# A change to a kernel

A Trainium2 kernel in raw Bass. Each change is traced through the code before it is run; then its result is given, and at the end why.

## The inputs

The reference program's inputs, by name, type and shape:

~~~text
L0_attn_x: float32 [2, 2048, 256]
L0_attn_ln1_w: float32 [256]
L0_attn_ln1_b: float32 [256]
L0_attn_q_w: float32 [64, 256]
L0_attn_q_b: float32 [64]
L0_attn_k_w: float32 [64, 256]
L0_attn_k_b: float32 [64]
L0_attn_v_w: float32 [256, 256]
L0_attn_v_b: float32 [256]
L0_attn_o_w: float32 [256, 256]
L0_attn_o_b: float32 [256]
L0_attn_ln2_w: float32 [256]
L0_attn_ln2_b: float32 [256]
L0_attn_f1_w: float32 [1024, 256]
L0_attn_f1_b: float32 [1024]
L0_attn_f2_w: float32 [256, 1024]
L0_attn_f2_b: float32 [256]
L0_ffn_gate_w: float32 [8, 256]
L0_ffn_w1: float32 [8, 1024, 256]
L0_ffn_b1: float32 [8, 1024]
L0_ffn_w2: float32 [8, 256, 1024]
L0_ffn_b2: float32 [8, 256]
L0_c: float32 [2, 256]
L0_wmod: float32 [256, 1536]
~~~

## The kernel

This version passes the check below. Parts that the changes do not touch are left out, as marked.

~~~python
from contextlib import ExitStack
import numpy as np
import concourse.bass as bass
from concourse import mybir
F32 = mybir.dt.float32
F32R = mybir.dt.float32r
BF16 = mybir.dt.bfloat16
I32 = mybir.dt.int32
U32 = mybir.dt.uint32
ALU = mybir.AluOpType
ACT = mybir.ActivationFunctionType
AX_X = mybir.AxisListType.X
P = 128
# ... lines 14 to 19 left out
def adaln_moe_program(nc, x, c, wmod, wqk, qk_b, ln1_w, ln1_b, v_w, v_b, o_w, o_b, ln2_w, ln2_b,
                      f1, f1_b, f2, f2_b, gate, w1, b1, w2, b2, out):
    B, N, D = x.shape
    KD = D // P
    H = f1.shape[-1]
# ... lines 25 to 27 left out
    TT = 2
    NT = B * TT
    GB = TT * P
    GW = NT * P
    NG = N // GB
    NF = wqk.shape[-1] // 2
    DV = D + 2
# ... lines 35 to 40 left out
    with ExitStack() as ctx:
        def sb(name, shape, dt=F32):
            return ctx.enter_context(nc.sbuf_tensor(name, shape, dt))
# ... lines 44 to 63 left out
        raw_up = sb("raw_up", [P, KD, H])
        raw_down = sb("raw_down", [P, MH, D])
        gate_sb = sb("gate_sb", [P, KD, E])
        mod = sb("mod", [P, B, 6, D])
        SA, CA, GA, SB_, CB, GATE_B = range(6)
        b2_all = mod[:, :, 0:4, :]
        ob_bc = sb("ob_bc", [P, D])
        f2b_bc = sb("f2b_bc", [P, D])
        bvo_bc = sb("bvo_bc", [P, D])
        gb_bc = sb("gb_bc", [P, 2, D])
        vec = sb("vec", [P, 16])
        LN1W, LN1B, LN2W, LN2B, VB = (slice(KD * n, KD * n + KD) for n in range(5))
        qkb = sb("qkb", [P, 3])
        f1b = sb("f1b", [P, MH])
        b1_all = sb("b1_all", [P, E, MH])
        b1_cur = sb("b1_cur", [P, MH])
# ... lines 80 to 86 stand in the diff
        slot_base = sb("slot_base", [P, E])
        neg_half = sb("neg_half", [P, NT])
        xa = sb("xa", [P, NT, D])
        hob = sb("hob", [P, NT, D])
        xn1 = sb("xn1", [P, NT, D])
        xt1_hi, xt1_lo = (sb(f"xt1_{s}", [P, KD, GW], F32R) for s in ("hi", "lo"))
# ... lines 93 to 105 stand in the diff
        h2 = sb("h2", [P, NT, D])
        xn2 = sb("xn2", [P, NT, D])
        res = sb("res", [P, NT, D])
        x2 = sb("x2", [P, NT, D])
        h3 = sb("h3", [P, NT, ROW])
        act_hi = sb_marked("act_hi", [P, MH, GW], F32R)
        act_lo = sb_marked("act_lo", [P, MH, GW], F32R)
        RING = 4
        gelu_ring = raw_down[:, :, :].rearrange("p (r m) d -> p r (m d)", r=RING)
        stats = sb("stats", [P, NT, 6])
        mv = [sb(f"mv{n}", [P, NT, 2]) for n in range(4)]
        neg_mean = [sb(f"neg_mean{n}", [P, NT]) for n in range(4)]
        shift = [sb(f"shift{n}", [P, NT]) for n in range(4)]
        ve = [sb(f"ve{n}", [P, NT]) for n in range(4)]
        rstd = [sb(f"rstd{n}", [P, NT]) for n in range(4)]
# ... lines 121 to 159 left out
        first_down = sb_over("first_down", [P, MH, D], "elu")
        xr = sb_over("xr", [P, NT, D], "down_lo")
        u = xn1
        v_raw = x2[:, 0:2, :]
        o_raw = x2[:, 2:4, :]
        wqk_raw = res[:, 0, :].rearrange("p (k n) -> p k n", k=KD)
        wvo_raw = hob[:, 0:2, :]
        rep = sb_over("rep", [P, 8, P], "xt2_hi")
        cvec = sb("cvec", [P, KD, B])
        csig = sb("csig", [P, KD, B])
        TP = [bank("tp0"), bank("tp1")]
        AT = [bank("at0"), bank("at1"), bank("at2")]
        FF = [bank("ff0"), bank("ff1")]
        YP = bank("yp")
# ... lines 174 to 180 stand in the diff
        s = {}
        def S(name):
            if name not in s:
                s[name] = sem(name)
            return s[name]
        for name in """ld_c ld_mod ld_mod_rest ld_vec ld_attn ld_ffn ld_first ld_rows consts mod_w mod_c silu_e silu_rep mod_mm mod_copied mod_ready
                prep_vec wvo_mm wvo_raw_ready wprep ffn_bias ffn_bias_mm bias_ready first_hi first_set pool_step dve_step
                x_loaded xr_loaded x2_stored scattered scattered_too
# ... lines 189 to 195 stand in the diff
                passed ve_a_ready ve_1_ready ve_2_ready ve_b_ready shift_1_ready shift_2_ready""".split():
            S(name)
        WHOLE = slice(0, NT)
        HALVES = [(NG - 1 + b, slice(TT * b, TT * b + TT)) for b in range(B)]
        half_rows_bank = [TP, FF]
        half_bank = [AT[1], AT[2]]
        NORM_A, NORM_1, NORM_2, NORM_B = range(4)
        VE = ["ve_a_ready", "ve_1_ready", "ve_2_ready", "ve_b_ready"]
        SHIFTED = {NORM_1: "shift_1_ready", NORM_2: "shift_2_ready"}
        NORMED = {NORM_1: "xn1_ready", NORM_2: "xn2_ready"}
        SCALED = {NORM_A: "rstd_a_ready", NORM_B: "rstd_b_ready"}
        APPLIED = {NORM_A: "h_ready", NORM_B: "h3_ready"}
        def alone(eng):
            eng.sem_inc(s["passed"], 1)
        def group_of(src, b, g):
            return src.rearrange("b (g t p) d -> b g p t d", t=TT, p=P)[b, g]
# ... lines 212 to 223 left out
        def other(both, e, parts=slice(None)):
# ... lines 225 to 235 left out
        def _(sp):
# ... lines 237 to 239 left out
            for b in range(B):
                sp.dma_start(xa[:, TT * b:TT * b + TT, :], group_of(x, b, 0)).then_inc(s["x_loaded"], 16)
# ... lines 242 to 249 left out
            sp.dma_start(raw_up[:], f1.rearrange("(k p) n -> p k n", p=P)).then_inc(s["ld_ffn"], 16)
# ... lines 251 to 256 left out
            def load_x(n):
                sp.wait_ge(s["xn1_ready"], n * B)
                sp.wait_ge(s["hob_ready"], n)
                for b in range(B):
                    sp.dma_start(xa[:, TT * b:TT * b + TT, :], group_of(x, b, n)).then_inc(s["x_loaded"], 16)
            def load_residual(a):
                sp.wait_ge(s["x2_ready"], a * B)
                for b in range(B):
                    sp.dma_start(xr[:, TT * b:TT * b + TT, :], group_of(x, b, a)).then_inc(s["xr_loaded"], 16)
            def load_last_residual():
                sp.wait_ge(s["xn1_ready"], NG * B)
                sp.wait_ge(s["hob_ready"], NG)
                for b in range(B):
                    sp.dma_start(xa[:, TT * b:TT * b + TT, :], group_of(x, b, NG - 1)).then_inc(s["xr_last"], 16)
            def store_x2(f):
                sp.wait_ge(s["x2_ready"], f * B + B)
                for b in range(B):
                    sp.dma_start(group_of(out, b, f), x2[:, TT * b:TT * b + TT, :]).then_inc(s["x2_stored"], 16)
            load_x(1)
            sp.wait_ge(s["wprep"], 4)
            load_residual(0)
            sp.wait_ge(s["pads_ready"], 3)
            for e in range(E):
                sp.dma_start(slots[e * CAP:e * CAP + TWO * P, :].rearrange("(s p) r -> p s r", p=P), pad_rows[:]) \
                    .then_inc(s["prefilled"], 16)
            load_x(2)
            store_x2(0)
            load_residual(1)
            with sp.Fori(2, NG - 1) as i:
                load_x(i + 1)
                store_x2(i - 1)
# ... lines 288 to 294 stand in the diff
            sp.wait_ge(s["h3_ready"], NG + 1)
            sp.wait_ge(s["res_ready"], NG)
            for e in range(E):
                sp.dma_start(b2_all[:, e // 4, e % 4, :], b2[e].partition_broadcast(P)).then_inc(s["b2_loaded"], 16)
            sp.wait_ge(s["table_ready"], 1)
            sp.wait_ge(s["pads_ready"], 3)
            for e in range(E // 2):
                pad(sp, e)
            sp.wait_ge(s["padded"], 16 * E)
            sp.wait_ge(s["scattered"], 32 * NT * NG - 32 * TT)
            sp.wait_ge(s["scattered_too"], 32 * TT)
            sp.wait_ge(s["x2_stored"], 16 * B * NG)
            def load_rows(e, u, width, i):
                sp.wait_ge(s["rt_done"], u)
                alone(sp)
# ... lines 310 to 328 left out
        def _(pe):
            def product(dst, lhs, rhs, chunks):
                last = None
                for k in range(chunks):
                    lh, ll = lhs(k)
                    rh, rl = rhs(k)
                    pe.matmul(dst, lh, rh, start=(k == 0), stop=False)
                    pe.matmul(dst, lh, rl, start=False, stop=False)
                    last = pe.matmul(dst, ll, rh, start=False, stop=(k == chunks - 1))
# ... lines 338 to 356 left out
            for k in range(KD):
                last = pe.matmul(YP[:, D:D + 1], wqk_raw[:, k, :], vec[:, LN1B.start + k:LN1B.start + k + 1],
# ... lines 359 to 361 left out
            for k in range(KD):
                pe.matmul(YP[:, 0:D], rep[:, 4 + k, :], wvo_raw[:, k, :], start=(k == 0), stop=False)
            for k in range(KD):
                last = pe.matmul(YP[:, 0:D], rep[:, 6 + k, :], o_raw[:, k, :], start=False, stop=(k == KD - 1))
# ... lines 366 to 370 left out
            def ffn_bias():
                pe.wait_ge(s["ld_ffn"], 16 * 6)
                for m in range(MH):
                    for k in range(KD):
                        last = pe.matmul(YP[:, F1B.start + m:F1B.start + m + 1], raw_up[:, k, P * m:P * m + P],
# ... lines 376 to 382 left out
            def t1(a, first=False):
# ... lines 384 to 386 left out
                else:
                    pe.wait_ge(s["h2_ready"], a)
                    pe.wait_ge(s["state_ready"], a)
                transpose_group(xn1, TP, "t1_done")
            def t2(f):
                pe.wait_ge(s["xn2_ready"], f * B + B)
                pe.wait_ge(s["h2_ready"], f + 1)
                transpose_group(xn2, [AT[1], AT[2]], "t2_done")
            def t3(g, A):
                pe.wait_ge(s["h3_ready"], g + 1)
                if A:
                    pe.wait_ge(s["t1_lo"], (g + 3) * KD)
                else:
                    pe.wait_ge(s["h2_ready"], NG)
                    pe.wait_ge(s["state_ready"], NG)
                transpose_group(h3, TP, "t3_done")
            def last_t3(b):
                g, tiles = HALVES[b]
                pe.wait_ge(s["h3_ready"], g + 1)
                if b == 0:
                    pe.wait_ge(s["t3_copied"], g * KD)
# ... lines 408 to 410 left out
            def queries_keys(a):
                pe.wait_ge(s["t1_hi"], a * KD + KD)
                pe.wait_ge(s["t1_lo"], a * KD + KD)
                product(AT[0][:], lambda k: (wqk_hi[:, k, :], wqk_lo[:, k, :]),
                        lambda k: (xt1_hi[:, k, :], xt1_lo[:, k, :]), KD).then_inc(s["qk_done"], 1)
            def logits_of(g, bank_, tiles):
                pe.wait_ge(s["t3_copied"], g * KD + KD)
# ... lines 418 to 422 left out
            def route(g):
                pe.wait_ge(s["x2_ready"], g * B + B)
                logits_of(g, YP, WHOLE)
            def values(a):
                for j in range(2):
                    for t in (2 * j, 2 * j + 1):
                        tok = slice(P * t, P * t + P)
                        last = product(AT[1 + j][:, D * (t % 2):D * (t % 2) + D],
# ... lines 431 to 443 left out
            def ffn_down(f, tiles):
                for t in tiles:
# ... lines 446 to 448 left out
                    for m in range(MH):
                        if t == 0:
                            pe.wait_ge(s["act_split"], f * MH + m + 1)
                        first, last = m == 0, m == MH - 1
                        dst = down_bank[t][:, 0:D]
                        pe.matmul(dst, act_hi[:, m, tok], down_hi[FFN][:, m, :], start=first, stop=False)
                        pe.matmul(dst, act_hi[:, m, tok], down_lo[FFN][:, m, :], start=False, stop=False)
                        done = pe.matmul(dst, act_lo[:, m, tok], down_hi[FFN][:, m, :], start=False, stop=last)
                    done.then_inc(s["ff2_done"], 1)
            def keys_back(a):
                pe.wait_ge(s["qk_ready"], a + 1)
                for t in range(TT):
                    last = pe.transpose(AT[0][:, P * t:P * t + P], keys[:, P * t:P * t + P], ident[:])
                last.then_inc(s["kt_done"], 1)
# ... lines 463 to 471 stand in the diff
                width = (tiles.stop - tiles.start) * E
                flat_picked = picked[:, tiles, :].rearrange("p t e -> p (t e)")
                pe.matmul(bank_[:, 2 * NT * E:2 * NT * E + width], below[:], flat_picked, start=True, stop=True)
# ... lines 475 to 495 stand in the diff
                    pe.wait_ge(s["t2_hi"], (i - 1) * KD + KD)
                    pe.wait_ge(s["t2_lo"], (i - 1) * KD + KD)
                    if not G:
                        pe.wait_ge(s["mod_copied"], 4)
                    ffn_up(i - 1, range(0, 1), first=not G)
                if A:
                    if G:
                        pe.wait_ge(s["ff2_read"], (i - 2) * NT + 3)
                    queries_keys(i)
                    values(i)
                if F:
                    ffn_up(i - 1, range(1, 2), first=not G)
                if first:
                    ffn_bias()
                if A:
                    keys_back(i)
                    scores(i)
                if F:
# ... lines 514 to 519 stand in the diff
                    route(i - 2)
                if A:
                    attend(i)
                if F:
                    ffn_up(i - 1, range(7, 8))
# ... lines 525 to 531 stand in the diff
                        pe.wait_ge(s["h2_ready"], i + 1)
                    ffn_down(i - 1, (2,))
                if first:
                    pe.wait_ge(s["mod_copied"], 2)
                    mod_products(2, 0)
                    mod_products(2, 1)
                if A:
                    t2(i)
                if F:
                    if G:
                        pe.wait_ge(s["pos_ready"], i - 1)
                    ffn_down(i - 1, (3,))
                if NEXT:
                    t1(i + 1)
            pe.wait_ge(s["consts"], 1)
# ... lines 547 to 562 left out
            def rows_back(u):
                pe.wait_ge(s["rows_loaded"], u * 16 + TWO * 16)
                pe.wait_ge(s["rt_lo_done"], u)
                for k in range(KD):
                    for t in range(TWO):
                        last = pe.transpose(TP[0][:, P * (TWO * k + t):P * (TWO * k + t) + P],
                                            rows[:, t, P * k:P * k + P], ident[:])
                last.then_inc(s["rt_done"], TWO)
            def third_back(u):
                pe.wait_ge(s["rows_loaded"], u * 16 + THREE * 16)
                pe.wait_ge(s["rt_lo_done"], u)
                for k in range(KD):
                    last = pe.transpose(TP[1][:, P * k:P * k + P], rows[:, TWO, P * k:P * k + P], ident[:])
# ... lines 576 to 601 left out
            def expert_down(u, width, w):
                pe.wait_ge(s["y_ready"], u)
                for t in range(width):
                    for m in range(MH):
                        if t == 0:
                            pe.wait_ge(s["r_split"], u * MH + width * (m + 1))
                        dst = y_bank[t][:, 0:D]
                        row = slice(P * t, P * t + P)
                        pe.matmul(dst, r_hi[:, m, row], down_hi[w][:, m, :], start=(m == 0), stop=False)
                        pe.matmul(dst, r_hi[:, m, row], down_lo[w][:, m, :], start=False, stop=False)
                        last = pe.matmul(dst, r_lo[:, m, row], down_hi[w][:, m, :], start=False, stop=(m == MH - 1))
# ... lines 613 to 630 left out
        def _(act):
# ... lines 632 to 640 left out
            def normed(kind, n, src, dst):
                act.wait_ge(s[SHIFTED[kind]], n + 1)
                for t in range(NT):
                    last = act.activation(dst[:, t, 0:D], src[:, t, 0:D], ACT.Identity, bias=shift[kind][:, t:t + 1],
                                          scale=rstd[kind][:, t:t + 1])
                    if t == TT - 1:
# ... lines 647 to 656 left out
            def last_rows(b):
                g, tiles = HALVES[b]
                cols = slice(P * tiles.start, P * tiles.stop)
                for k in range(KD):
                    act.wait_ge(s["t3_done"], g * KD + k + 1)
                    act.activation(h3t[:, k, cols], half_rows_bank[b][k][:, cols], ACT.Copy).then_inc(s["t3_copied"], 1)
            def last_exp(b):
                g, tiles = HALVES[b]
                act.wait_ge(s["gap_ready"], g + 1)
# ... lines 666 to 668 left out
            for k in range(KD):
                act.activation(up_hi[FFN][:, k, :], raw_up[:, k, :], ACT.Identity,
# ... lines 671 to 684 left out
            def gelu(f, chunks):
                for m in chunks:
                    act.wait_ge(s["ff1_done"], f * MH + m + 1)
                    act.wait_ge(s["act_split"], f * MH + max(0, m - RING + 1))
# ... lines 689 to 691 left out
            def attention_rows(a):
                act.wait_ge(s["v_done"], a * 2)
                head(xt1_hi, TP, "t1_done", "t1_hi", a * KD)
            def iteration(i, A, F, G, NEXT, first=False):
                if A:
                    act.wait_ge(s["qk_done"], i + 1)
                    act.activation(elu[:], AT[0][:], ACT.Relu, bias=qkb[:, 2:3], scale=-1.0).then_inc(s["elu_min"], 1)
                    act.wait_ge(s["elu_min"], i + 1)
                    act.activation(elu[:], elu[:], ACT.Exp, scale=-1.0).then_inc(s["elu_exp"], 1)
                if first:
                    down_heads()
                if F:
                    act.wait_ge(s["ff2_done"], (i - 1) * NT)
                    gelu(i - 1, range(0, 2))
                if F:
# ... lines 707 to 713 stand in the diff
                    gelu(i - 1, range(3, 5))
                if G:
                    head(h3t, TP, "t3_done", "t3_copied", (i - 2) * KD)
                if F and not A:
                    act.wait_ge(s["ld_first"], 32)
                    act.activation(down_hi[0][:], first_down[:], ACT.Copy).then_inc(s["first_hi"], 1)
                if F:
                    gelu(i - 1, range(5, 8))
                if G:
                    act.wait_ge(s["gap_ready"], i - 1)
                    act.activation(e2[:], gap[:], ACT.Exp).then_inc(s["gate_exp"], 1)
                if first:
                    act.wait_ge(s["ld_first"], 16)
                    act.activation(up_hi[0][:], first_up[:], ACT.Copy).then_inc(s["first_hi"], 1)
                    norm_h(1)
                if A:
# ... lines 730 to 732 left out
                if A:
                    act.wait_ge(s["ff1_done"], i * MH)
                    head(xt2_hi, [AT[1], AT[2]], "t2_done", "t2_hi", i * KD)
                if NEXT:
                    if not first:
                        norm_h(i + 1, G and [i - 1])
# ... lines 739 to 759 left out
            def rows_head(u):
                act.wait_ge(s["rt_done"], u + TWO)
                act.activation(rt_hi[:, :, 0:TWO * P], TP[0][:].rearrange("p (k n) -> p k n", k=KD), ACT.Copy) \
                    .then_inc(s["rt_hi_done"], TWO)
            def expert_tile(u, width):
                if width == THREE:
                    act.wait_ge(s["rt_done"], u + THREE)
                    act.activation(rt_hi[:, :, TWO * P:THREE * P], TP[1][:, 0:KD * P].rearrange("p (k n) -> p k n", k=KD),
# ... lines 768 to 781 left out
            with experts(act) as e:
                pairs, odd, units = expert(act, e)
                act.wait_ge(s["up_loaded"], e * 16 + 16)
                act.activation(other(up_hi_both, e), raw_up[:], ACT.Copy).then_inc(s["up_hi_ready"], 1)
# ... lines 786 to 792 left out
        def _(dve):
# ... lines 794 to 805 left out
            step(V.memset(state[:], 0.0))
            step(V.memset(q1[:], 0.0))
            step(V.memset(val[:, :, D:DV], 1.0))
# ... lines 809 to 812 left out
            step(V.memset(h3[:, TT:NT, META + 5:META + 6], 1.0))
            dve.wait_ge(s["silu_e"], 1)
            step(V.tensor_scalar(csig[:], csig[:], 1.0, None, ALU.add))
# ... lines 816 to 818 left out
            step(V.tensor_tensor(csig[:], csig[:], cvec[:], ALU.mult))
            settle()
            dve.wait_ge(s["mod_c"], 1)
            for k in range(KD):
                for b in range(B):
                    V.tensor_scalar(rep[:, B * k + b, :], ones[:], csig[:, k, b:b + 1], None, ALU.mult) \
                        .then_inc(s["silu_rep"], 1)
            dve.wait_ge(s["ld_vec"], 16 * 5)
            for n, src in enumerate((LN1B, VB)):
                for k in range(KD):
                    V.tensor_scalar(rep[:, 4 + 2 * n + k, :], ones[:], vec[:, src.start + k:src.start + k + 1], None,
                                    ALU.mult).then_inc(s["prep_vec"], 1)
# ... lines 831 to 838 left out
            def norm_stats(kind, n, src):
                moments(kind, src, WHOLE)
                dve.wait_ge(s[SHIFTED[kind]], n)
                V.tensor_scalar(neg_mean[kind][:], mv[kind][:, :, 0], -1.0, None, ALU.mult).then_inc(s[VE[kind]], 1)
                V.tensor_scalar(ve[kind][:], mv[kind][:, :, 1], LN_EPS, None, ALU.add).then_inc(s[VE[kind]], 1)
            def half(b):
                return slice(TT * b, TT * b + TT)
            def variances(kind, src, tiles):
                moments(kind, src, tiles)
                V.tensor_scalar(ve[kind][:, tiles], mv[kind][:, tiles, 1], LN_EPS, None, ALU.add).then_inc(s[VE[kind]], 1)
            def centre(kind, dst, src, one_plus, tiles):
                for t in range(tiles.start, tiles.stop):
                    step(V.scalar_tensor_tensor(dst[:, t, 0:D], src[:, t, 0:D], mv[kind][:, t, 0:1],
                                                mod[:, t // TT, one_plus, :], ALU.subtract, ALU.mult))
            def scale(kind, dst, src, shift_row, tiles):
                for t in range(tiles.start, tiles.stop):
                    last = V.scalar_tensor_tensor(dst[:, t, 0:D], src[:, t, 0:D], rstd[kind][:, t:t + 1],
                                                  mod[:, t // TT, shift_row, :], ALU.mult, ALU.add)
# ... lines 857 to 869 left out
            def stats_2(a):
                dve.wait_ge(s["h2_ready"], a + 1)
# ... lines 872 to 875 left out
            def last_modulate(b):
# ... lines 877 to 879 left out
                if b == 0:
                    dve.wait_ge(s["scattered"], (NG - 2) * (32 * NT) + 32 * TT)
                else:
                    dve.wait_ge(s["scattered_too"], 32 * TT)
# ... lines 884 to 892 left out
            def modulate(rows_, one_plus, shift_row, done):
                for b in range(B):
                    part = rows_[:, TT * b:TT * b + TT, 0:D]
                    step(V.tensor_tensor(part, part, mod[:, b, one_plus:one_plus + 1, :].broadcast_to([P, TT, D]), ALU.mult))
                settle()
                for b in range(B):
                    part = rows_[:, TT * b:TT * b + TT, 0:D]
                    last = V.tensor_tensor(part, part, mod[:, b, shift_row:shift_row + 1, :].broadcast_to([P, TT, D]),
                                           ALU.add)
# ... lines 902 to 904 left out
            for t in range(NT):
                step(V.tensor_scalar(xa[:, t, :], xa[:, t, :], mv[NORM_A][:, t, 0:1], rstd[NORM_A][:, t:t + 1],
                                     ALU.subtract, ALU.mult))
            for b in range(B):
                dve.wait_ge(s["mod_mm"], b + 1)
                step(V.tensor_copy(mod[:, b, SA, :], mod_bank[b][:, 0:D]))
                V.tensor_scalar(mod[:, b, CA, :], mod_bank[b][:, D:2 * D], 1.0, None, ALU.add).then_inc(s["mod_ready"], 1)
            def floor_gate(row, scratch, done):
                g = mod[:, :, row, :]
                step(V.tensor_scalar(scratch, g, 0.0, 2.0, ALU.is_ge, ALU.mult))
# ... lines 915 to 917 left out
                step(V.tensor_tensor(g, g, scratch, ALU.mult))
                settle()
                V.scalar_tensor_tensor(g, g, 0.25, scratch, ALU.max, ALU.mult).then_inc(s[done], 1)
# ... lines 921 to 925 left out
            for k in range(KD):
                step(V.tensor_scalar(elu[:, P * k:P * k + P], wqk_raw[:, k, :],
                                     vec[:, LN1W.start + k:LN1W.start + k + 1], None, ALU.mult))
# ... lines 929 to 935 left out
            for k in range(KD):
                step(V.tensor_scalar(h2[:, k, :], FF[1][:, D * k:D * k + D],
                                     vec[:, LN1W.start + k:LN1W.start + k + 1], None, ALU.mult))
# ... lines 939 to 945 left out
            V.tensor_copy(bvo_bc[:], YP[:, 0:D]).then_inc(s["wprep"], 1)
            step(V.tensor_tensor(qkb[:, 0:1], qkb[:, 0:1], YP[:, D:D + 1], ALU.add))
            settle()
            step(V.tensor_scalar(qkb[:, 2:3], qkb[:, 0:1], -1.0, None, ALU.mult))
            V.tensor_scalar(qkb[:, 1:2], qkb[:, 0:1], 1.0, None, ALU.add).then_inc(s["wprep"], 1)
            settle()
            dve.sem_inc(s["wprep"], 1)
            for k in range(KD):
                dve.wait_ge(s["ffn_bias"], k + 1)
                V.scalar_tensor_tensor(up_lo[FFN][:, k, :], raw_up[:, k, :], vec[:, LN2W.start + k:LN2W.start + k + 1],
                                       up_hi[FFN][:, k, :].bitcast(F32), ALU.mult, ALU.subtract) \
                    .then_inc(s["bias_ready"], 1)
            dve.wait_ge(s["consts"], 1)
            V.tensor_copy(next_slot[:], slot_base[:]).then_inc(s["bias_ready"], 1)
# ... lines 960 to 964 left out
                    V.tensor_tensor(down_lo[FFN][:, 2 * n:2 * n + 2, :], raw_down[:, 2 * n:2 * n + 2, :],
                                    down_hi[FFN][:, 2 * n:2 * n + 2, :].bitcast(F32), ALU.subtract) \
                        .then_inc(s["bias_ready"], 1)
            def rest(hi, lo, banks, hi_done, lo_done, n):
                for k in range(KD):
                    dve.wait_ge(s[hi_done], n * KD + k + 1)
                    V.tensor_tensor(lo[:, k, :], banks[k][:], hi[:, k, :].bitcast(F32), ALU.subtract) \
                        .then_inc(s[lo_done], 1)
            def elu_max(a):
                dve.wait_ge(s["elu_exp"], a + 1)
                dve.wait_ge(s["av_done"], a * NT)
                step(V.scalar_tensor_tensor(qk[:], AT[0][:], qkb[:, 1:2], elu[:], ALU.add, ALU.max))
                settle()
                step(V.tensor_copy(q1[FEATS[1], 0:GB], qk[FEATS[0], GB:GW]))
# ... lines 979 to 985 stand in the diff
                                    bvo_bc[:, None, :].broadcast_to([P, TT, D]), ALU.add).then_inc(s["v_ready"], 1)
            def split_act(f, chunks):
                for m in chunks:
                    dve.wait_ge(s["gelu_done"], f * MH + m + 1)
                    V.tensor_tensor(act_lo[:, m, :], gelu_ring[:, m % RING, :], act_hi[:, m, :].bitcast(F32),
                                    ALU.subtract).then_inc(s["act_split"], 1)
            def best_two(g, bank_=YP, tiles=WHOLE):
                n = tiles.stop - tiles.start
                numbers = range(tiles.start, tiles.stop)
                dve.wait_ge(s["gate_done"], g + 1)
                step(V.tensor_copy(logits[:, tiles, :],
                                   bank_[:, E * tiles.start:E * tiles.stop].rearrange("p (t e) -> p t e", t=n)))
                settle()
                alone(dve)
                for t in numbers:
                    step(V.max(top[:, t, :], logits[:, t, :]))
                settle()
                V.tensor_tensor(gap[:, tiles], top[:, tiles, 1], top[:, tiles, 0], ALU.subtract).then_inc(s["gap_ready"], 1)
# ... lines 1004 to 1009 left out
                step(V.tensor_scalar(token[:, tiles], token[:, tiles], float(GB), None, ALU.add))
# ... lines 1011 to 1014 left out
                V.tensor_tensor(picked[:, tiles, :], chosen[:, 0, tiles], chosen[:, 1, tiles], ALU.add) \
                    .then_inc(s["picked_ready"], 1)
            def gate_weights(g, tiles=WHOLE):
                dve.wait_ge(s["gate_exp"], g + 1)
                step(V.tensor_scalar(e2p1[:, tiles], e2[:, tiles], 1.0, None, ALU.add))
# ... lines 1020 to 1022 left out
                V.tensor_copy(h3[:, tiles, META + 2], e2p1[:, tiles]).then_inc(s["weights_ready"], 1)
                V.tensor_tensor(h3[:, tiles, META + 3], e2p1[:, tiles], e2[:, tiles], ALU.mult) \
                    .then_inc(s["weights_ready"], 1)
            def slots_of(g, bank_=YP, tiles=WHOLE):
                n = tiles.stop - tiles.start
                dve.wait_ge(s["rank_done"], g + 1)
                step(V.tensor_tensor(place[:, tiles, :],
                                     bank_[:, 2 * NT * E:(2 * NT + n) * E].rearrange("p (t e) -> p t e", t=n),
                                     next_slot[:, None, :].broadcast_to([P, n, E]), ALU.add))
                step(V.tensor_copy(totals[:, tiles, :],
                                   bank_[:, 3 * NT * E:(3 * NT + n) * E].rearrange("p (t e) -> p t e", t=n)))
                settle()
                for t in range(tiles.start, tiles.stop):
                    if t < tiles.stop - 1:
                        step(V.tensor_tensor(place[:, t + 1:tiles.stop, :], place[:, t + 1:tiles.stop, :],
                                             totals[:, t:t + 1, :].broadcast_to([P, tiles.stop - 1 - t, E]), ALU.add))
                    step(V.tensor_tensor(next_slot[:], next_slot[:], totals[:, t, :], ALU.add))
                    settle()
                step(V.tensor_tensor(place2[:, :, tiles], chosen[:, :, tiles],
                                     place[:, None, tiles, :].broadcast_to([P, 2, n, E]), ALU.mult))
                settle()
                pos_ct = pos[:].rearrange("p (c t) -> p c t", c=2)
                pos_u_ct = pos_u[:].rearrange("p (c t) -> p c t", c=2)
                step(V.tensor_reduce(pos_ct[:, :, tiles], place2[:, :, tiles, :], AX_X, ALU.add))
                settle()
                V.tensor_copy(pos_u_ct[:, :, tiles], pos_ct[:, :, tiles]).then_inc(s["pos_ready"], 1)
# ... lines 1049 to 1055 stand in the diff
                dve.wait_ge(s["xn2_ready"], a * B)
                for n, (b, t, bk) in enumerate(ATTENDED):
                    dve.wait_ge(s["av_done"], a * NT + n + 1)
                    step(V.tensor_scalar(rden[:, TT * b + t:TT * b + t + 1], bk[:, D:D + 1], ATTN_EPS, None, ALU.add))
                settle()
                step(V.reciprocal(rden[:], rden[:]))
                settle()
                for b, t, bk in ATTENDED:
                    row = TT * b + t
# ... lines 1065 to 1073 stand in the diff
            def ffn_tiles_out(f):
                dve.wait_ge(s["x2_stored"], f * 32)
                dve.wait_ge(s["res_ready"], f + 1)
                for t in range(NT - 1):
                    tile_out(f, t)
            def first_half_out(f):
                add_residual(f, 0)
                stats_x2(f, 0)
            def add_residual(f, b, last=False):
                dve.wait_ge(s["ff2_read"], f * NT + TT * b + TT)
                part = half(b)
                step(V.tensor_tensor(x2[:, part, :], x2[:, part, :], mod[:, b, GA:GA + 1, :].broadcast_to([P, TT, D]),
                                     ALU.mult))
                settle()
                if last:
# ... lines 1089 to 1092 left out
                V.tensor_tensor(x2[:, part, :], x2[:, part, :], x_rows[:, part, :], ALU.add).then_inc(s["x2_ready"], 1)
            def iteration(i, A, F, G, NEXT, first=False):
                if G:
                    tile_out(i - 2, NT - 1)
                if A:
                    rest(xt1_hi, xt1_lo, TP, "t1_hi", "t1_lo", i)
                if G:
# ... lines 1100 to 1103 left out
                if G:
                    stats_x2(i - 2, 1)
                if F and not A:
# ... lines 1107 to 1109 left out
                if A:
                    elu_max(i)
                    values_out(i)
                if G:
# ... lines 1114 to 1116 left out
                if first:
                    dve.wait_ge(s["ffn_bias_mm"], 1)
                    V.tensor_tensor(f1b[:], f1b[:], YP[:, F1B], ALU.add).then_inc(s["bias_ready"], 1)
                if G:
                    h3_of(i - 2)
                if A:
                    mask(i)
                if F and A and not G:
                    dve.wait_ge(s["mod_copied"], 4)
                    step(V.tensor_scalar(mod[:, :, CB, :], mod[:, :, CB, :], 1.0, None, ALU.add))
                    floor_gate(GATE_B, gb_bc[:], "mod_ready")
                    dve.wait_ge(s["mod_ready"], 4)
                    step(V.tensor_copy(gb_bc[:, 0, :], mod[:, 0, GATE_B, :]))
                    step(V.tensor_tensor(gb_bc[:, 1, :], mod[:, 1, GATE_B, :], mod[:, 0, GATE_B, :], ALU.subtract))
                if F and not A:
                    dve.wait_ge(s["first_hi"], 2)
                    V.tensor_tensor(down_lo[0][:], first_down[:], down_hi[0][:].bitcast(F32), ALU.subtract) \
                        .then_inc(s["first_set"], 1)
                if first:
                    dve.wait_ge(s["mod_copied"], 2)
                    floor_gate(GA, gb_bc[:], "mod_ready")
                    h_of(1)
                    stats_h(1)
                elif NEXT:
                    stats_x(i + 1)
                if F:
# ... lines 1143 to 1148 stand in the diff
                    split_act(i - 1, range(5, 6))
                if A:
                    attended(i)
                if F:
                    split_act(i - 1, range(6, 7))
                if G:
                    slots_of(i - 2)
                if F:
                    split_act(i - 1, range(7, 8))
                if A:
                    stats_2(i)
                    carry_state(i)
                if G:
                    gate_weights(i - 2)
# ... lines 1163 to 1168 left out
                if F and A:
                    ffn_tiles_out(i - 1)
                if A:
                    rest(xt2_hi, xt2_lo, [AT[1], AT[2]], "t2_hi", "t2_lo", i)
                if F and A:
# ... lines 1174 to 1204 left out
            step(V.tensor_scalar(cnt_f[:, ALL, :], cnt_f[:, COUNT, :], float(P - 1), None, ALU.add))
# ... lines 1206 to 1221 left out
            step(V.tensor_scalar(cnt_f[:, PAIRS, :], cnt_f[:, HALF, :], -2.0, None, ALU.mult))
            settle()
            step(V.tensor_tensor(cnt_f[:, ODD, :], cnt_f[:, ALL, :], cnt_f[:, PAIRS, :], ALU.add))
# ... lines 1225 to 1227 left out
            step(V.tensor_tensor(cnt_f[:, PACKED, :], cnt_f[:, PAIRS, :], cnt_f[:, HALF, :], ALU.add))
            for e in range(1, E):
                step(V.tensor_tensor(cnt_f[:, UNITS, e:e + 1], cnt_f[:, UNITS, e - 1:e], cnt_f[:, ALL, e - 1:e], ALU.add))
# ... lines 1231 to 1238 left out
            def rows_rest(u):
                dve.wait_ge(s["rt_hi_done"], u + TWO)
                V.tensor_tensor(rt_lo[:, :, 0:TWO * P], TP[0][:].rearrange("p (k n) -> p k n", k=KD),
# ... lines 1242 to 1245 left out
            def third_rest(u):
                dve.wait_ge(s["rt_hi_done"], u + THREE)
                V.tensor_tensor(rt_lo[:, :, TWO * P:THREE * P], TP[1][:, 0:KD * P].rearrange("p (k n) -> p k n", k=KD),
                                rt_hi[:, :, TWO * P:THREE * P].bitcast(F32), ALU.subtract).then_inc(s["rt_lo_done"], 1)
            def expert_tile(e, u, width, pairs):
                base[0] = (NG - 4) * DVE_ROUND + e * HEAD + (u - TWO) * UNIT
                before = steps[0]
# ... lines 1253 to 1265 left out
                step(V.tensor_tensor(w_two[:, 0:width], is_e[:, 0:width], meta[:, 0:width, 2:4], ALU.mult), width - 1)
                settle()
                step(V.tensor_reduce(w_row[:, 0:width], w_two[:, 0:width], AX_X, ALU.add))
                step(V.tensor_copy(tok_u[:, 0:width], meta[:, 0:width, 4]))
                for t in range(width):
                    step(V.scalar_tensor_tensor(g_row[:, t, :], gb_bc[:, 1, :], meta[:, t, 5:6],
                                                gb_bc[:, 0, :], ALU.mult, ALU.add))
# ... lines 1273 to 1275 left out
                for t in range(width):
                    dve.wait_ge(s["l2_done"], u + t + 1)
                    step(V.tensor_tensor(y[:, t, :], y_bank[t][:, 0:D], b2_cur[:], ALU.add))
                    settle()
                    V.scalar_tensor_tensor(y[:, t, :], y[:, t, :], w_row[:, t:t + 1], g_row[:, t, :],
                                           ALU.mult, ALU.mult).then_inc(s["y_ready"], 1)
                assert steps[0] - before == width * UNIT, steps[0] - before
                steps[0] = before
# ... lines 1284 to 1287 left out
            with experts(dve) as e:
# ... lines 1289 to 1292 left out
                V.tensor_tensor(other(up_lo_both, e), raw_up[:], other(up_hi_both, e).bitcast(F32), ALU.subtract) \
                    .then_inc(s["up_ready"], 1)
                base[0] = (NG - 4) * DVE_ROUND + e * HEAD + (units - TWO) * UNIT
                before = steps[0]
# ... lines 1297 to 1299 left out
                step(V.tensor_scalar(cur_e[:], cur_e[:], 1.0, None, ALU.add))
                settle()
                alone(dve)
                assert steps[0] - before == HEAD
# ... lines 1304 to 1309 left out
        def _(pool):
            G_ = nc.gpsimd
            steps = [0]
            base = [0]
            def step(ins):
                steps[0] += 1
                ins.then_inc(s["pool_step"], 1)
            def settle():
                pool.wait_ge(s["pool_step"], base[0] + steps[0])
            pool.sem_inc(s["rows_loaded"], TWO * 16)
            for t in (ident,):
                step(G_.memset(t[:], 0.0))
            step(G_.memset(causal[:], 1.0))
            step(G_.memset(below[:], 1.0))
            step(G_.memset(pad_rows[:], 0.0))
# ... lines 1325 to 1331 stand in the diff
                                  pattern=[[1, P]], channel_multiplier=-1))
            step(G_.iota(expert_id[:], pattern=[[1, E]], base=0, channel_multiplier=0,
                         allow_small_or_imprecise_dtypes=True))
            step(G_.iota(slot_base[:], pattern=[[CAP, E]], base=0, channel_multiplier=0,
                         allow_small_or_imprecise_dtypes=True))
            step(G_.iota(token[:].rearrange("p (b t) -> p b t", b=B), pattern=[[N, B], [P, TT]], base=0,
                         channel_multiplier=1, allow_small_or_imprecise_dtypes=True))
            for t in range(TWO):
                G_.memset(pad_rows[:, t, META + 4:META + 5], float(T)).then_inc(s["pads_ready"], 1)
            step(G_.iota(skip_u[:], pattern=[[0, 1]], base=T, channel_multiplier=0))
            settle()
            G_.memset(e2[:], 0.0).then_inc(s["pads_ready"], 1)
            pool.drain().then_inc(s["consts"], 1)
            def power(kind, n):
                pool.wait_ge(s[NORMED[kind]], n * B)
# ... lines 1347 to 1349 left out
                G_.tensor_tensor(shift[kind][:], neg_mean[kind][:], rstd[kind][:], ALU.mult) \
# ... lines 1351 to 1355 left out
            def h_plus_ob(n):
                pool.wait_ge(s["h2_ready"], n)
                pool.wait_ge(s["h_ready"], n + 1)
                G_.tensor_tensor(hob[:], xa[:], ob_bc[:, None, :].broadcast_to([P, NT, D]), ALU.add) \
                    .then_inc(s["hob_ready"], 1)
            def scatter(g, tiles=WHOLE, done="scattered"):
                pool.wait_ge(s["pos_ready"], g + 1)
                pool.wait_ge(s["weights_ready"], g * 2 + 2)
# ... lines 1364 to 1368 left out
            def residual(a):
                pool.wait_ge(s["h2_ready"], a + 1)
                pool.wait_ge(s["ff2_read"], a * NT)
                G_.tensor_tensor(res[:], h2[:], f2b_bc[:, None, :].broadcast_to([P, NT, D]), ALU.add) \
                    .then_inc(s["res_ready"], 1)
            def load_up(e):
                G_.dma_start(raw_up[:], w1[e].rearrange("(k p) n -> p k n", p=P)).then_inc(s["up_loaded"], 16)
            def load_down(e):
                G_.dma_start(raw_down[:], w2[e].rearrange("(m p) n -> p m n", p=P)).then_inc(s["down_loaded"], 16)
            def iteration(i, A, F, G, NEXT, first=False):
                if G:
# ... lines 1380 to 1387 left out
                if A:
# ... lines 1389 to 1393 left out
                if G and A:
# ... lines 1395 to 1424 left out
            pool.wait_ge(s["act_split"], NG * MH)
# ... lines 1426 to 1434 left out
            def sum_rows(u, width):
                for t in range(width):
                    pool.wait_ge(s["y_ready"], u + t + 1)
                    alone(pool)
                    G_.indirect_dma_start(out.rearrange("b n d -> (b n) d"),
                                          bass.IndirectOffsetOnAxis(ap=tok_u[:, t:t + 1], axis=0),
                                          y[:, t, :], None, bounds_check=T - 1, oob_is_err=False,
                                          compute_op=ALU.add).then_inc(s["summed"], 16)
            pool.wait_ge(s["x2_stored"], 16 * B * NG)
            for t in range(2):
                G_.indirect_dma_start(out.rearrange("b n d -> (b n) d"),
                                      bass.IndirectOffsetOnAxis(ap=skip_u[:, 0:1], axis=0),
                                      pad_rows[:, t, 0:D], None, bounds_check=T - 1, oob_is_err=False,
                                      compute_op=ALU.add).then_inc(s["summed"], 16)
# ... lines 1449 to 1512 left out
~~~

## The check

Each version is built for the chip and then run in the instruction-level simulator with its race detector on. The run must end, and the outputs must be finite and agree with the reference within bounds. A version can fail by a data race, a semaphore race, a deadlock, NaN or inf, wrong values, a read of memory that it has not written, or a refusal by the build. The simulator fills memory that was never written with NaN and refuses most reads of bytes that still belong to an earlier tile.

## Change 1, to the kernel above

~~~diff
--- before.py
+++ after.py
@@ -80,7 +80,7 @@
         b2_cur = sb("b2_cur", [P, D])
         ones = sb("ones", [P, P])
         ident = sb("ident", [P, P])
-        causal = sb("causal", [P, 3 * P])
+        causal = sb("causal", [P, 2 * P])
         below = sb("below", [P, P], BF16)
         ones_bf = sb("ones_bf", [P, P], BF16)
         expert_id = sb("expert_id", [P, E])
@@ -93,13 +93,14 @@
         xt2_hi = sb_marked("xt2_hi", [P, KD, GW], F32R)
         xt2_lo = sb("xt2_lo", [P, KD, GW], F32R)
         h3t = raw_up[:, 0, :].rearrange("p (k n) -> p k n", k=KD)
-        probs = raw_up[:, 1, 0:2 * 384].rearrange("p (b n) -> p b n", b=B)
+        probs = raw_up[:, 1, 0:2 * GB].rearrange("p (b n) -> p b n", b=B)
         elu = sb_marked("elu", [P, GW])
         qk = sb("qk", [P, GW])
         q1 = sb("q1", [P, GW])
         kt = sb("kt", [P, NT, P])
         val = sb("val", [P, NT, DV])
         state = sb("state", [P, DV])
+        middle = sb("middle", [P, DV])
         FEATS = [slice(NF * b, NF * b + NF) for b in range(B)]
         keys = qk[:, GB:GW]
         queries = [qk, q1]
@@ -174,7 +175,7 @@
         mod_bank = [TP[0], TP[1], FF[0], FF[1], FF[0], FF[1]]
         F1B = slice(D + 8, D + 8 + MH)
         down_bank = [FF[0], FF[1], AT[0], YP]
-        carry_bank = TP[1]
+        carry_bank = [YP[:, P:P + DV], TP[1][:, 0:DV]]
         ATTENDED = ((0, 0, AT[0]), (1, 0, AT[2]), (0, 1, AT[1]), (1, 1, TP[0]))
         up_bank = {TWO: [FF[0], FF[1], AT[0], AT[1]], THREE: [FF[0], FF[1], AT[0]]}
         y_bank = [YP, AT[2], AT[1]]
@@ -189,7 +190,7 @@
                 t1_done t2_done t3_done qk_done v_done kt_done s_done av_done kv_done ff1_done ff2_done
                 gate_done rank_done t1_hi t2_hi t3_copied elu_exp gate_exp gelu_done kt_copied
                 t1_lo t2_lo h_ready hob_ready xn1_ready elu_min qk_ready
-                v_ready act_split gap_ready picked_ready pos_ready weights_ready masked h2_ready state_ready xn2_ready
+                v_ready act_split gap_ready picked_ready pos_ready weights_ready masked h2_ready state_ready xn2_ready middle_ready
                 ff2_read x2_ready h3_ready res_ready phase1_over xr_last rstd_a_ready rstd_b_ready
                 table_ready prefilled padded rows_loaded up_loaded down_loaded up_hi_ready up_ready down_hi_ready down_ready rt_done l1_done l2_done relu_done rt_hi_done
                 r_split rt_lo_done meta_read y_ready summed b2_loaded gb_ready pads_ready act_step
@@ -288,7 +289,7 @@
                 load_residual(i)
             load_last_residual()
             sp.wait_ge(s["av_done"], NG * NT)
-            sp.wait_ge(s["kv_done"], NG)
+            sp.wait_ge(s["kv_done"], NG * TT)
             sp.dma_start(first_down[:], w2[0].rearrange("(m p) n -> p m n", p=P)).then_inc(s["ld_first"], 16)
             store_x2(NG - 2)
             store_x2(NG - 1)
@@ -463,9 +464,9 @@
             def scores(a):
                 for b in range(B):
                     pe.wait_ge(s["v_ready"], a * B + b + 1)
-                    pe.matmul(AT[1 + b][:, 0:GB], keys[FEATS[b], 0:P], queries[b][FEATS[b], 0:GB], start=True, stop=True)
+                    pe.matmul(AT[1 + b][:, 0:P], keys[FEATS[b], 0:P], queries[b][FEATS[b], 0:P], start=True, stop=True)
                 for b in range(B):
-                    pe.matmul(AT[1 + b][:, GB:GB + P], keys[FEATS[b], P:GB], queries[b][FEATS[b], P:GB],
+                    pe.matmul(AT[1 + b][:, P:GB], keys[FEATS[b], P:GB], queries[b][FEATS[b], P:GB],
                               start=True, stop=True).then_inc(s["s_done"], 1)
             def ranks(g, bank_=YP, tiles=WHOLE):
                 pe.wait_ge(s["picked_ready"], g + 1)
@@ -475,21 +476,21 @@
                 pe.matmul(bank_[:, 3 * NT * E:3 * NT * E + width], ones_bf[:], flat_picked, start=True, stop=True) \
                     .then_inc(s["rank_done"], 1)
             def attend(a):
-                pe.wait_ge(s["kt_copied"], a + 1)
                 for b, t, dst in ATTENDED:
                     pe.wait_ge(s["masked"], a * B + b + 1)
-                    pe.matmul(dst[:, 0:DV], probs[:, b, P * t:P * t + P], val[:, TT * b, :], start=True, stop=False)
-                    if t:
-                        pe.matmul(dst[:, 0:DV], probs[:, b, 2 * P:3 * P], val[:, TT * b + 1, :], start=False, stop=False)
+                    pe.matmul(dst[:, 0:DV], probs[:, b, P * t:P * t + P], val[:, TT * b + t, :], start=True, stop=False)
                 pe.wait_ge(s["state_ready"], a)
+                pe.wait_ge(s["middle_ready"], a + 1)
                 for b, t, dst in ATTENDED:
-                    pe.matmul(dst[:, 0:DV], queries[b][FEATS[b], P * t:P * t + P], state[FEATS[b], :],
+                    before = middle if t else state
+                    pe.matmul(dst[:, 0:DV], queries[b][FEATS[b], P * t:P * t + P], before[FEATS[b], :],
                               start=False, stop=True).then_inc(s["av_done"], 1)
-            def carry(a):
-                for t in range(TT):
-                    for b in range(B):
-                        last = pe.matmul(carry_bank[FEATS[b], 0:DV], kt[:, t, FEATS[b]], val[:, TT * b + t, :],
-                                         start=(t == 0), stop=(t == TT - 1))
+            def carry(a, t):
+                if t == 0:
+                    pe.wait_ge(s["kt_copied"], a + 1)
+                for b in range(B):
+                    last = pe.matmul(carry_bank[t][FEATS[b], :], kt[:, t, FEATS[b]], val[:, TT * b + t, :],
+                                     start=True, stop=True)
                 last.then_inc(s["kv_done"], 1)
             def iteration(i, A, F, G, NEXT, first=False):
                 if F:
@@ -514,6 +515,8 @@
                     ffn_up(i - 1, range(2, 6))
                 if G:
                     t3(i - 2, A)
+                if A:
+                    carry(i, 0)
                 if F:
                     ffn_up(i - 1, range(6, 7))
                 if G:
@@ -525,7 +528,7 @@
                 if G:
                     ranks(i - 2)
                 if A:
-                    carry(i)
+                    carry(i, 1)
                 if F:
                     ffn_down(i - 1, (0, 1))
                     if A:
@@ -707,7 +710,7 @@
                     gelu(i - 1, range(2, 3))
                 if A:
                     act.wait_ge(s["kt_done"], i + 1)
-                    act.wait_ge(s["kv_done"], i)
+                    act.wait_ge(s["kv_done"], i * TT)
                     act.activation(kt[:, 0:TT, :], AT[0][:, 0:GB].rearrange("p (t n) -> p t n", t=TT), ACT.Copy) \
                         .then_inc(s["kt_copied"], 1)
                 if F:
@@ -979,7 +982,7 @@
                 settle()
                 V.tensor_copy(keys[FEATS[0], :], qk[FEATS[1], 0:GB]).then_inc(s["qk_ready"], 1)
             def values_out(a):
-                dve.wait_ge(s["kv_done"], a)
+                dve.wait_ge(s["kv_done"], a * TT)
                 for b in range(B):
                     dve.wait_ge(s["v_done"], a * B + b + 1)
                     V.tensor_tensor(val[:, TT * b:TT * b + TT, 0:D], AT[1 + b][:].rearrange("p (t n) -> p t n", t=TT),
@@ -1049,7 +1052,7 @@
             def mask(a):
                 for b in range(B):
                     dve.wait_ge(s["s_done"], a * B + b + 1)
-                    V.tensor_tensor(probs[:, b, :], AT[1 + b][:, 0:3 * P], causal[:], ALU.mult).then_inc(s["masked"], 1)
+                    V.tensor_tensor(probs[:, b, :], AT[1 + b][:, 0:GB], causal[:], ALU.mult).then_inc(s["masked"], 1)
             def attended(a):
                 dve.wait_ge(s["hob_ready"], a + 1)
                 dve.wait_ge(s["res_ready"], a)
@@ -1065,9 +1068,14 @@
                     last = V.scalar_tensor_tensor(h2[:, row, :], bk[:, 0:D], rden[:, row:row + 1], hob[:, row, :],
                                                   ALU.mult, ALU.add)
                 last.then_inc(s["h2_ready"], 1)
+            def middle_state(a):
+                dve.wait_ge(s["kv_done"], a * TT + 1)
+                dve.wait_ge(s["state_ready"], a)
+                V.tensor_tensor(middle[:], state[:], carry_bank[0], ALU.add).then_inc(s["middle_ready"], 1)
             def carry_state(a):
-                dve.wait_ge(s["kv_done"], a + 1)
-                V.tensor_tensor(state[:], state[:], carry_bank[:, 0:DV], ALU.add).then_inc(s["state_ready"], 1)
+                dve.wait_ge(s["kv_done"], a * TT + TT)
+                dve.wait_ge(s["middle_ready"], a + 1)
+                V.tensor_tensor(state[:], middle[:], carry_bank[1], ALU.add).then_inc(s["state_ready"], 1)
             def tile_out(f, t):
                 dve.wait_ge(s["ff2_done"], f * NT + t + 1)
                 V.tensor_tensor(x2[:, t, :], down_bank[t][:, 0:D], res[:, t, :], ALU.add).then_inc(s["ff2_read"], 1)
@@ -1143,6 +1151,8 @@
                     split_act(i - 1, range(2, 5))
                 if NEXT and not first:
                     centre_x()
+                if A:
+                    middle_state(i)
                 if G:
                     best_two(i - 2)
                 if F:
@@ -1325,7 +1335,7 @@
             settle()
             step(G_.affine_select(out=ident[:], in_=ident[:], compare_op=ALU.not_equal, fill=1.0, base=0,
                                   pattern=[[-1, P]], channel_multiplier=1))
-            for o in (0, 2):
+            for o in range(TT):
                 step(G_.affine_select(out=causal[:, P * o:P * o + P], in_=causal[:, P * o:P * o + P],
                                       compare_op=ALU.is_ge, fill=0.0, base=0, pattern=[[1, P]], channel_multiplier=-1))
             step(G_.affine_select(out=below[:], in_=below[:], compare_op=ALU.is_gt, fill=0.0, base=0,
~~~

### Trace

1. The hunks in order.
- `causal` shrinks from `[P, 3 * P]` to `[P, 2 * P]`.
- `probs` becomes 2 * GB wide over `raw_up[:, 1]`, and `middle` `[P, DV]` is new in SBUF.
- `carry_bank` becomes two places: `YP[:, P:P + DV]` and `TP[1][:, 0:DV]`.
- Semaphore `middle_ready` is new.
- The SP wait on `kv_done` becomes `NG * TT`.
- `scores` writes only the two diagonal blocks, into columns 0:P and P:GB of AT[1] and AT[2].
- `attend` drops the cross-tile product, drops the `kt_copied` wait, and waits for `middle_ready`. Its t=1 rows use `middle`.
- `carry(a, t)` is called twice: after `t3(i - 2, A)`, and at the old place.
- The ACT and DVE waits on `kv_done` become `* TT`.
- `mask` reads 0:GB. `middle_state` is new, and `carry_state` starts from `middle`. `middle_state(i)` runs before `best_two(i - 2)`.
- The `affine_select` loop covers o = 0 and 1.

2. Sizes. P = 128. `values` puts two D-wide tiles in one bank and `vec` holds 5 * KD columns in 16, so D = 256, KD = 2 and DV = 258. `NT` = 4 and GB = 256. The `gelu` ranges reach 8, so MH = 8. `carry_bank[0]` is YP columns 128 to 385, inside the 512 of the bank. `F1B = slice(D + 8, D + 8 + MH)` is columns 264 to 271.

3. Arithmetic. For t=0 the output is the masked block times `val` tile 0, plus queries times `state`. For t=1 it is masked block (1,1) times `val` tile 1, plus queries times `middle`, which is `state` plus the tile-0 keys times values. The removed product of query tile 1 with key tile 0 is thus carried by `middle`. `state` ends as `middle` plus the tile-1 product. Both 128-wide halves of `causal` get the triangle. The values agree.

4. Counts of `kv_done`. Each `carry` call increments once on its last matmul, so iteration a leaves 2a + 2. The ACT copy into `kt` waits for `i * TT`, which is the end of carry(i-1, 1). `values_out` waits for `a * TT`. SP waits for 2 * NG, the total over NG iterations with A. These are all reachable.

5. Could the new waits form a cycle? PE reaches `carry(i, 0)` after `keys_back` and `scores`. It waits for `kt_copied` i+1, and ACT sets that after `kt_done` and `kv_done` 2i, both already given. DVE `middle_state(i)` needs `kv_done` 2i+1 from this carry. Before it stands `split_act(i - 1, range(2, 5))`, which needs up chunks to 4, and PE issues chunks to 5 earlier. `attend` then waits for `middle_ready` i+1. No cycle appears in the printed lines.

6. Could `middle` or `state` be overwritten while PE reads it? `middle_state(a)` waits for `kv_done` 2a+1, from a matmul after attend(a-1) on PE. The Trainium skill's TensorE page has MATMULs complete in program order, so attend(a-1) is over. `carry_state(a)` waits for 2a+2, after attend(a). Both are closed. `middle` is written in full (all 128 partitions, DV columns) before its first read, by `middle_ready` 1. Its operands are one SBUF and one PSUM tensor, which VectorE may take.

7. Is YP free of `tile_out(i - 2, 3)` when `carry(i, 0)` writes it? With G, PE has passed `t3(i - 2, A)`, whose `h3_ready` wait follows from the normalised x2 rows and so from that tile. `scores` has also waited for `v_ready`, later than `tile_out` in DVE order. Closed.

8. First trip, i = 0, A only and `first`. PE order is: `ffn_bias()` writes `YP[:, F1B.start + m:...]`, columns 264 to 271. Then `keys_back(0)` waits for `qk_ready` 1, `scores(0)` waits for `v_ready` 1 and 2, and `carry(0, 0)` waits for `kt_copied` 1 and writes YP 128 to 385 with start=True. DVE order is: `elu_max(0)`, `values_out(0)` (which gives `v_ready`), then `dve.wait_ge(s["ffn_bias_mm"], 1)` and `V.tensor_tensor(f1b[:], f1b[:], YP[:, F1B], ALU.add)`. Then comes `mask(0)`.

9. Does anything hold carry(0, 0) until the `f1b` read is done? `v_ready` is incremented before the read. `kt_copied` comes from ACT, which in the printed lines waits for `kt_done` and `kv_done` 0, neither behind the read. The first wait of PE that proves the read finished is `masked` in `attend`, which is after carry(0, 0). The read increments `bias_ready`, and PE has no printed wait for it here. The body of `down_heads` and the tail of `ffn_bias` are left out, so they cannot be counted on. The printed lines leave the write of columns 128 to 385 and the read of 264 to 271 unordered, on the same bytes. In the old code carry went to TP[1] after `attend`, so this pair did not exist.

10. Middle trip, i = 2 with A, F and G. PE issues carry(2, 0) into YP, then up chunk 6, then `route(0)`, which waits for `x2_ready` 2 and, in `logits_of`, for `t3_copied`, and writes the logits at YP columns from 0. DVE `middle_state(2)` reads YP 128 to 385 after `kv_done` 5. `middle_ready` is first waited for in `attend(2)`, which PE reaches after `route(0)`. So could the route matmuls run during the `middle_state` read?

11. `x2_ready` comes from an earlier part of DVE's iteration and `t3_copied` from ACT, and neither follows `middle_state`. Chunk 6 depends on earlier `gelu` chunks, whose `act_split` counts DVE gives before `middle_state`. Nothing printed orders the two. The columns are disjoint (`best_two` reads E columns per tile from 0, ranks fit below 128), but the bank and all four quadrants are the same. The Trainium skill's PSUM page says that a TensorE write and a VectorE access to one bank and quadrant at once raise a collision even at disjoint columns, and that guarding is by bank × quadrant (by bank is the simple version), not by address. This recurs in each iteration with A and G.

12. Remaining places. `ffn_down(i - 1, (3,))` writes YP after `attend`, so after `middle_ready`: closed. `ranks` waits for `picked_ready`, later in DVE order: closed. TP[1] for carry(i, 1) follows `attend`; with G, the `t3_copied` wait in `route` frees the bank. `probs` keeps its writer `mask` and its `masked` waits.

13. Weighing. Values, counts and waits on `kv_done` hold, and no cycle shows. Two unordered PE/DVE pairs on bank YP stand. The first met is in iteration 0, the overlap of carry(0, 0) with the `f1b` read. The second is `route(i - 2)` against `middle_state(i)`. Neither rests on a missing value, so a report of a data race or bank conflict is expected before any output is compared. The remaining doubt is a hidden wait in the left-out lines.

Verdict before the run: it fails with a data race (chance of passing: 11 in 100).

### Result

The version failed with a data race.

~~~text
PsumBankConflict: PSUM bank conflict (core 0): PE WRITE(yp) and the earlier DVE READ(yp) both use PSUM bank 7, partitions 0-31, and nothing orders them: the earlier instruction is DVE instruction #87 and engine PE is only synchronized with DVE instructions through #86.
Prior Instruction I-3208 : DVE TensorTensor wait:S[ffn_bias_mm]>=1 out=[dt.float32@f1b_set:[[8, 128], [1, 8]]] in=[dt.float32@f1b_set:[[8, 128], [1, 8]], dt.float32@yp_set+264:[[512, 128], [1, 8]]] op=AluOpType.add  update:S[bias_ready]++1
Current Instruction I-519 :  PE Matmult wait:S[kt_copied]>=1 out=[dt.float32@yp_set+128:[[512, 64], [1, 258]]] in=[dt.float32@val_set:[[1032, 128], [1, 258]], dt.float32@kt_set:[[512, 128], [1, 64]]] start_tensor_calc=True stop_tensor_calc=True tile_size=(128, 64) tile_position=(0, 0) 
~~~

## Trying a fix

Step 9 found it: DVE #87 is the `f1b` add reading `yp_set+264`; PE I-519, `carry(0, 0)`, writes `yp_set+128` after only `kt_copied`. A repair needs PE waits behind that read and, for step 11's pair, behind `middle_state(i)` before `route(i - 2)`.

~~~diff
--- before.py
+++ after.py
@@ -489,4 +489,5 @@
                 if t == 0:
                     pe.wait_ge(s["kt_copied"], a + 1)
+                    pe.wait_ge(s["masked"], a * B + B)
                 for b in range(B):
                     last = pe.matmul(carry_bank[t][FEATS[b], :], kt[:, t, FEATS[b]], val[:, TT * b + t, :],
@@ -521,4 +522,6 @@
                     ffn_up(i - 1, range(6, 7))
                 if G:
+                    if A:
+                        pe.wait_ge(s["middle_ready"], i + 1)
                     route(i - 2)
                 if A:
~~~

`mask(0)` follows the `f1b` add on DVE, so `masked` 2 orders `carry(0, 0)` behind it; its `s_done` comes from `scores`, already issued. `middle_ready` i + 1 closes the `yp` read before the logits. DVE gives it before `best_two(i - 2)`, and `attend` needed it anyway, so no cycle shows. The main risk is a dependence in left-out DVE or Pool lines, or another fault that the first stop hid. Passing looks likely. Chance of passing: 84 in 100.

The patched version passed the check.

The pass confirms that the two waits suffice for the check; it proves neither hunk alone, and the patched version was not run on a chip. It cures the fault. "A repair needs PE waits" is too strong for the first pair: with the `f1b` add moved before `values_out(0)` on DVE, the `v_ready` waits that `scores(0)` already makes would cover the read (not run). The `masked` wait recurs in every iteration, though the `f1b` read is in the first, giving up overlap of `carry(i, 0)` with `mask(i)`. It could stand under `if first:`.

## Why change 1 failed

The deciding rule, in the message and on the Trainium skill's PSUM page, is that different engines' accesses to one bank and quadrant need ordering. Before the change the carry stood in `TP[1]`, after `attend` and its wait for `masked`, so it met no setup read. The fault can show on a chip too (not run): accesses that overlap in time raise `PSUM_COLLISION`, and a matmul landing first would replace the sums that `f1b` needs.

The trace in hindsight. Step 9 decided it and holds. The message settles the doubt about a hidden wait in the unprinted lines for that pair.

The second pair, `route(i - 2)` against `middle_state(i)`, was not reached by the failing run. The patched version orders it by waiting for `middle_ready` before `route(i - 2)`, so no run shows whether the check would have reported it. Step 11 leaned on `ffn_up`, whose body is left out, when it said what chunk 6 depends on. Step 2 inferred D = 256 loosely, and the message's offset 264 = D + 8 confirms it.

To carry over. When an accumulator is moved into a PSUM bank that holds other short-lived results, list every access to that bank, one-time setup reads in the first iteration included, and set the accumulator's own new reader against the bank's other writers. Check that each pair from two engines on the same quadrant is ordered, in one direction or the other, by a wait on an increment that the earlier access, or a later compute instruction or a drain of its engine, gives on completion, whatever the columns.
